# A change to a kernel

A Trainium2 kernel in raw Bass for eight cores. Each change is traced through the code before it is run; then its result is given, and at the end why.

## The inputs

From the reference program:

~~~python
kernel_name = 'mk_perceiver_d2_seqx_r4_91d9c7'
~~~

The reference program's inputs, by name, type and shape, before any split over the cores:

~~~text
x: float32 [4, 64, 1024]
ctx_4096: float32 [4, 1024, 1024]
L0_xattn_x1_scale: float32 [1]
L0_xattn_x1_zp: float32 [1]
L0_xattn_x2_scale: float32 [1]
L0_xattn_x2_zp: float32 [1]
L0_attn_w_qkv: float32 [1536, 1024]
L0_attn_w_o: float32 [1024, 1024]
L0_ffn_weight: float32 [1024, 1024]
L0_ffn_bias: float32 [1024]
L0_ffn_gate_w: float32 [8, 1024]
L0_ffn_in_channel_scale: float32 [8, 1024]
L0_ffn_out_channel_scale: float32 [8, 1024]
L1_xattn_Wq: float32 [1024, 4096]
L1_xattn_Wk: float32 [1024, 512]
L1_xattn_Wv: float32 [1024, 512]
L1_xattn_Wo: float32 [4096, 1024]
L1_attn_w_qkv: float32 [6144, 1024]
L1_attn_w_dense: float32 [1024, 4096]
L1_ffn_gate_qweight: int32 [128, 2752]
L1_ffn_gate_scales: float32 [8, 2752]
L1_ffn_gate_qzeros: int32 [8, 344]
L1_ffn_gate_g_idx: int32 [1024]
L1_ffn_up_qweight: int32 [128, 2752]
L1_ffn_up_scales: float32 [8, 2752]
L1_ffn_up_qzeros: int32 [8, 344]
L1_ffn_up_g_idx: int32 [1024]
L1_ffn_down_qweight: int32 [344, 1024]
L1_ffn_down_scales: float32 [21, 1024]
L1_ffn_down_qzeros: int32 [21, 128]
L1_ffn_down_g_idx: int32 [2752]
~~~

## The kernel

This version passes the check below. Parts that the changes do not touch are left out, as marked.

~~~python
from contextlib import ExitStack
import numpy as np
import concourse.bass as bass
from concourse import mybir
F32 = mybir.dt.float32
BF16 = mybir.dt.bfloat16
I32 = mybir.dt.int32
U8 = mybir.dt.uint8
ALU = mybir.AluOpType
ACT = mybir.ActivationFunctionType
AX = mybir.AxisListType.X
CORES = 8
P = 128
B, S, D = 4, 64, 1024
HALF = D // 2
KT = D // P
# ... lines 17 to 24 left out
KTX = NKX // P + 1
# ... lines 26 to 28 left out
INTER, PACK = 2752, 8
RI = INTER // PACK
RB = [(0, 128), (128, 128), (256, RI - 256)]
IQ = INTER // 4
PIECES = [(0, 512), (512, IQ - 512)]
S3W = IQ + PIECES[1][1]
GROUPS = 8, INTER // 128
ND = 24
NS = 288
SOWN = S // 2
SMALL = 16 * 11
STREAM = [("ctxT0", 1), ("kvx", 4), ("ctx", 4), ("ctxT1", 1), ("q0", 4), ("kv0", 2), ("ctxT2", 1), ("wo0", 4),
# ... lines 41 to 68 left out
def build(nc, a, y_d):
    with ExitStack() as ctx:
        def sb(name, shape, dt):
            return ctx.enter_context(nc.sbuf_tensor(name, shape, dt))
        def sems(names):
            return [ctx.enter_context(nc.semaphore(n)) for n in names.split()]
        V, A, M, G = nc.vector, nc.scalar, nc.tensor, nc.gpsimd
# ... lines 76 to 83 stand in the diff
        own = sb("own", [P, S], F32)
        mask = sb("mask", [P, S], F32)
        st = sb("st", [P, 192], F32)
        ring = sb("ring", [P, NF, CH], F32)
        region_a = sb("region_a", [P, 24576], BF16)
        region_b = sb("region_b", [P, 17920], BF16)
        region_c = sb("region_c", [P, 19200], BF16)
        stage = sb("stage", [P, 3 * NS], F32)
        ps = ctx.enter_context(nc.psum_tensor("ps", [P, 8, 512], F32))
        class Carve:
            def __init__(self, region, at=0):
                self.at, self.region = at // 2, region
            def __call__(self, n, dt=BF16):
                size = n if dt == BF16 else 2 * n
                r = self.region[:, self.at:self.at + size]
                self.at += size
                assert self.at <= self.region.shape[1], self.at * 2
                return r if dt == BF16 else r.bitcast(dt)
# ... lines 102 to 107 left out
        def bank(i, n=1):
            return ps[:, i:i + n, :].rearrange("p b c -> p (b c)")
        def half(h):
            return slice(64 * h, 64 * h + 64)
        w_in = sems(" ".join(f"w_in{i}" for i in range(NF)))
        w_first = sems("w_first0 w_first1")
        split_hi_done, split_lo_done, w_used = sems("split_hi_done split_lo_done w_used")
        const_in, small_in, x_in, pads_set = sems("const_in small_in x_in pads_set")
        dve_step, = sems("dve_step")
# ... lines 117 to 133 left out
        ln_stat, ln_swapped, ln_var, ln_std, ln_rows, x_new = sems("ln_stat ln_swapped ln_var ln_std ln_rows x_new")
        tr_done, tr_act, tr_dve = sems("tr_done tr_act tr_dve")
# ... lines 136 to 151 left out
        def ln_finish(k):
            V.wait_ge(ln_std, k + 1)
            dchain(V.reciprocal(rstd, std))
            V.tensor_scalar(ln[:], x[:], mean_var[:, 0:1], rstd, ALU.subtract, ALU.mult).then_inc(ln_rows, 1)
        TURN_BANKS = ((0, 2), (0, 1), (0, 2), (0, 1), (0, 1), (6, 7))
        def turn_tensor(n):
            for b in range(4):
                ins = M.transpose(bank(TURN_BANKS[n][b // 2])[:, b % 2 * P:(b % 2 + 1) * P], ln[:, b * P:(b + 1) * P], ident[:])
# ... lines 160 to 165 left out
        def turn_scalar(n):
            A.wait_ge(tr_done, 2 * n + 1)
            A.copy(blocks_of(xT[:], 0, 2), turned(bank(TURN_BANKS[n][0]), 2)).then_inc(tr_act, 1)
        def turn_vector(n):
            V.wait_ge(tr_done, 2 * n + 2)
            V.tensor_copy(blocks_of(xT[:], 2, 2), turned(bank(TURN_BANKS[n][1]), 2)).then_inc(tr_dve, 1)
# ... lines 172 to 174 left out
        def xT_of(k):
            return xT[:, k, :]
        par = column(4)
        rcp1, rcp2, ss = column(1), column(1), column(1)
        par_ready, q1_rows, code_act, code_done = sems("par_ready q1_rows code_act code_done")
        ca = Carve(region_a)
        wkv = [ca(KT * D).rearrange("p (k n) -> p k n", k=KT) for _ in range(2)]
        ctxT = [ca(2 * CH).rearrange("p (s k n) -> p s k n", s=2, k=KT) for _ in range(2)]
        cb = Carve(region_b)
        kx = [cb(KVX * NKX).rearrange("p (h c) -> p h c", h=KVX) for _ in range(2)]
        vx = [cb(KTX * KVX * HDX).rearrange("p (t c) -> p t c", t=KTX) for _ in range(2)]
        kv_done, kv_hi, kv_lo = sems("kv_done kv_hi kv_lo")
# ... lines 187 to 195 left out
        def split_hi(name, i, halves=(0, 1)):
# ... lines 197 to 199 left out
            for h in halves:
# ... lines 201 to 205 left out
                A.copy(split_target(name, i)[0][:, c], slot(g)[:, c]).then_inc(split_hi_done, 1)
        def split_lo(name, i, halves=(0, 1)):
            g = split_chunk(name, i)
            hi, lo = split_target(name, i)
            for h in halves:
                V.wait_ge(split_hi_done, SPLIT_AT[g, h])
                c = slice(h * CH // 2, (h + 1) * CH // 2)
                V.tensor_tensor(lo[:, c], slot(g)[:, c], hi[:, c], ALU.subtract).then_inc(split_lo_done, 1)
        def kv_steps(n, ks):
            c, r = n // 4, n % 4
            out = kv_bank(n)
            for k in ks:
                for pi, (a_, w) in enumerate(PAIRS):
                    f, l = k == 0 and pi == 0, k == KT - 1 and pi == 2
# ... lines 220 to 240 left out
        def kv_scalar(n):
            A.wait_ge(kv_done, n + 1)
            A.copy(*kv_target(n, 0)).then_inc(kv_hi, 1)
        def kv_vector(n):
            V.wait_ge(kv_hi, n + 1)
            dst, src = kv_target(n, 1)
            V.tensor_tensor(dst, src, kv_target(n, 0)[0], ALU.subtract).then_inc(kv_lo, 1)
        c1 = Carve(region_c)
# ... lines 249 to 263 left out
        (rot_done, v_ready, qk_turned, q_act, k_act, k_dve, sc_done0, sm_in, sm_exp, probs_ready, pt_done0, pt_act0,
         pt_dve0, av_done0, av_act0, av_dve0) = sems(
# ... lines 266 to 269 left out
        scales0 = c1(2 * D, F32).rearrange("p (a c) -> p a c", a=2)
        gate0 = c1(KT * 8, F32).rearrange("p (k e) -> p k e", k=KT)
        routeT = c1(P, F32)
        route, rt_max, rt_sum = column(8), column(1), column(1)
        (sign_done, xh_done, route_done, route_in, route_exp, route_ready, routeT_done, routeT_ready, scales_done, scaled,
         oscale_kept) = sems("sign_done xh_done route_done route_in route_exp route_ready routeT_done routeT_ready "
                             "scales_done scaled oscale_kept")
        c3 = Carve(region_c)
        qx = [c3(HX * S).rearrange("p (h t) -> p h t", h=HX) for _ in range(2)]
        qrow3 = [c3(HALF, F32) for _ in range(2)]
        krow3 = c3(HALF, F32)
        lat = c3(UNITS * S, F32).rearrange("p (n c) -> p n c", c=S)
        ca5 = Carve(region_a)
        qw = ca5(2 * INTER, I32).rearrange("p (m n) -> p m n", m=2)
        hot = ca5(2 * PACK * P)
        assert ca5.at <= 2 * KT * D
        ca3 = Carve(region_a, ca5.at * 2)
        probx = [ca3(NKX, F32) for _ in range(2)]
        at_hot3 = ca3.at
        pTx = [ca3(KTX * P).rearrange("p (t c) -> p t c", t=KTX) for _ in range(2)]
        orow = [ca3(P, F32) for _ in range(2)]
        ox = ca3(HX * S, F32).rearrange("p (h t) -> p h t", h=HX)
        FFN_C = c3.at * 2 + 2304
        TURN_QX = (0, 1, 5, 1)
        mx, nmax, den, rden = (column(2) for _ in range(4))
        esum = column(4).rearrange("p (u c) -> p u c", u=2)
        mx_lat = column(UNITS)
        (xl_done, qrow_done, trq_done, qx_hi, qx_lo, latkv_done, latv_hi, latv_lo, krow_ready, trk_done, latk_hi,
         latk_lo, lat_done, lat_kept, lat_max, sx_done, mx_step, den_step, nmax_ready, ex_done, px_done, px_hi,
         px_lo, pv_done, o_ready, ot_done, ox_done) = sems(
            "xl_done qrow_done trq_done qx_hi qx_lo latkv_done latv_hi latv_lo krow_ready trk_done latk_hi "
# ... lines 301 to 305 left out
        c4 = Carve(region_b)
        qrow1 = [c4(HALF, F32) for _ in range(2)]
        krow1 = c4(HALF, F32)
        qT1 = [c4(8 * S, F32).rearrange("p (h t) -> p h t", h=8) for _ in range(2)]
        kT1 = c4(KV1 * S, F32).rearrange("p (h t) -> p h t", h=KV1)
        AT_V1 = c4.at * 2
        v1 = c4(KV1 * HD1, F32).rearrange("p (j c) -> p j c", j=KV1)
        prob1 = [c4(4 * S, F32).rearrange("p (i c) -> p i c", i=4) for _ in range(2)]
        pT1 = [c4(2 * P, F32).rearrange("p (i c) -> p i c", i=2) for _ in range(2)]
        att1 = c4(H1 * S, F32).rearrange("p (h t) -> p h t", h=H1)
        (krow1_ready, trk1_done, kT1_ready, v1_ready, qrow1_ready, trq1_done, qT1_ready, sc_done1, sm_in1, sm_exp1,
         probs1, pt_done1, pT1_ready, av_done1, att1_ready) = sems(
            "krow1_ready trk1_done kT1_ready v1_ready qrow1_ready trq1_done qT1_ready sc_done1 sm_in1 sm_exp1 "
            "probs1 pt_done1 pT1_ready av_done1 att1_ready")
        WD_BANK = 4
        cc5 = Carve(region_c, FFN_C)
# ... lines 322 to 329 stand in the diff
        hotT = cc6((2 * PACK + ND) * 32, F32).rearrange("p (c g) -> p c g", g=32)
        szd = cc6(D, F32)
        szd3 = szd.rearrange("p (c j) -> p c j", j=PACK)
        zd = cc6(D // PACK, I32)
        assert cc6.at * 2 <= FFN_C
# ... lines 335 to 346 stand in the diff
        gT, iota = sb("gT", [P, n_tables], I32), sb("iota", [P, 32], F32)
        spread_of, level = sb("spread_of", [P, 96], F32), column(4)
        gTf, gTn = column(n_tables), column(n_tables)
        qw_in, qd_in, part_in_a, part_in_b, part_step, ffn_in = sems("qw_in qd_in part_in_a part_in_b part_step ffn_in")
        identh_set, hot3_set, hot_done, hot_act, s3_set, zeros_set, rows_set = sems(
            "identh_set hot3_set hot_done hot_act s3_set zeros_set rows_set")
        xj_done, xj_act, xj_dve, xs_done, xs_ready, scale_spread, code_kept, scale_kept, weight_vec, weight_pool, unpacked, gu_used = sems(
            "xj_done xj_act xj_dve xs_done xs_ready scale_spread code_kept scale_kept weight_vec weight_pool unpacked gu_used")
        sil_done, h_done, ht_done, ht_act, ht_dve, hs_done, hs_ready, y_done, y_ready, out_done = sems(
            "sil_done h_done ht_done ht_act ht_dve hs_done hs_ready y_done y_ready out_done")
        UNIT_ITEMS = [(e + 2 * b, m, q) for m in range(2) for e in range(2) for b in range(4) for q in range(3)]
        DOWN_ITEMS = [(e + 2 * b, rb) for e in range(2) for rb in range(3) for b in range(4)]
# ... lines 359 to 365 stand in the diff
            return ring[:, g, o:o + 1024]
        def w_pair(i):
            return w_slot(i).rearrange("p (h n) -> p h n", h=2)
        def w_four(i):
            w = PIECES[1][1]
            return w_slot(i)[:, 0:4 * w].rearrange("p (b i n) -> p b i n", b=2, i=2)
        POOL_FIRST = 12
# ... lines 373 to 379 stand in the diff
            return 6 if VEC_NO[i] % 2 == 0 else 0
        def pools_below(i):
            return sum(k < i for k in POOL_UNITS)
        def vecs_below(i):
            return i - pools_below(i)
        def made(eng, i):
            if i in POOL_NO:
                eng.wait_ge(weight_pool, POOL_NO[i] + 1)
# ... lines 388 to 394 stand in the diff
                (q0, w), code = PIECES[q // 2], (codes[m] if j % 2 else qw[:, m, :]).bitcast(U8)
                if q < 2:
# ... lines 397 to 403 stand in the diff
            if i < NP and i % 3 == 2:
                return pair[:, :, 0:2 * PIECES[1][1]].rearrange("p b (i n) -> p b i n", i=2)
            return pair if i < NP else pair[0:RB[DOWN_ITEMS[i - NP][1]][1]]
        def pool_rows(i):
            return P if i < NP else RB[DOWN_ITEMS[i - NP][1]][1]
        def group_rows(m):
            return slice(64 * m, 64 * m + GROUPS[0])
        def gu_bank(m, q):
            return bank(((4, 5), (2, 3))[m][q])
        def tile(c):
            return slice(SOWN * c, SOWN * (c + 1))
        def down_tile(u):
            j, rb = DOWN_ITEMS[u]
            return 3 * j + rb, RB[rb][1], j % 2 * 3 + rb, j // 2
# ... lines 418 to 428 left out
        def _(sp):
# ... lines 430 to 437 left out
            for g, h in FIRST_HALVES:
                c = slice(h * CH // 2, (h + 1) * CH // 2)
                sp.dma_start(slot(g)[:, c], a["stream"][g][:, c]).then_inc(w_in[g] if h else w_first[g], 16)
            sp.dma_start(x[:], a["x"]).then_inc(x_in, 16)
            for dst, src in ((ident[:], "ident"), (swap[:], "swap"), (par, "small")):
                sp.dma_start(dst, a[src]).then_inc(const_in, 16)
            for g in range(2, FIRST["q0"]):
                load(g)
            for dst, src in ((mask[:], "mask"), (rope.rearrange("p a c -> p (a c)"), "rope"), (blockmask, "blockmask"),
# ... lines 447 to 449 left out
                sp.dma_start(dst, a[src]).then_inc(small_in, 16)
            for g in range(FIRST["q0"], FIRST["k1"] + NF):
# ... lines 452 to 456 left out
            for dst, src in ((szd[0:32], a["s_d"]), (zd[0:32], a["z_d"])):
                sp.dma_start(dst, src).then_inc(ffn_in, 16)
# ... lines 459 to 461 left out
            for dst, src in ((qd[:, 0:2], a["qd"][0:256].rearrange("(r p) n -> p r n", p=P)),
                             (qd[0:RI - 256, 2], a["qd"][256:RI])):
                sp.dma_start(dst, src).then_inc(qd_in, 16)
# ... lines 465 to 468 left out
        def _(_g):
# ... lines 470 to 472 left out
            G.tensor_copy(identh[:], ident[:]).then_inc(identh_set, 1)
# ... lines 474 to 483 left out
            for i, (src, c, n) in enumerate(parts):
# ... lines 485 to 491 left out
                dst = (s3_all if src == "s3_gu" else s3d)[:, c:c + n]
                d = int(src == "s3_d")
                second, third = level[:, d:d + 1], level[:, 2 + d:3 + d]
                step(G.tensor_scalar(dst, f, second, None, ALU.mult))
                step(G.tensor_tensor(rest, f, dst, ALU.subtract))
                step(G.tensor_scalar(dst, rest, third, None, ALU.mult))
                step(G.tensor_tensor(rest, rest, dst, ALU.subtract))
                step(G.tensor_scalar(dst, rest, 1.0, None, ALU.mult))
            G.engine_nop().then_inc(s3_set, 1)
            for n, i in enumerate(POOL_UNITS):
                if i < NW:
                    G.wait_ge(w_used, USE_NO[LAST + i // 2])
                elif i - NW < NP:
                    G.wait_ge(gu_used, i - NW + 1)
                G.wait_ge(code_kept, n + 1)
                G.wait_ge(scale_kept, n + 1)
                rows = pool_rows(i)
                G.tensor_tensor(w_slot(i)[0:rows], code_sb[n % 2][0:rows], scale_sb[n % 2][0:rows], ALU.mult
                                ).then_inc(weight_pool, 1)
        @block.tensor
        def _(_m):
            for k in range(KT):
                M.wait_ge(split_lo_done, SPLIT_AT[FIRST["kvx"] + k // 2, k % 2])
                for n in range(4):
                    ins = kv_steps(n, (k,))
                    if k == KT - 1:
# ... lines 518 to 593 left out
            M.transpose(bank(0)[0:8, 0:P], route, ident[:]).then_inc(routeT_done, 1)
# ... lines 595 to 647 left out
            M.wait_ge(xl_done, 1)
# ... lines 649 to 675 left out
            def turn_out(n):
# ... lines 677 to 679 left out
                M.transpose(out_block, orow[n % 2], ident[:]).then_inc(ot_done, 1)
# ... lines 681 to 686 left out
            for n in range(UNITS):
# ... lines 688 to 701 left out
                for kt in range(KTX):
                    rows = 64 if kt == KTX - 1 else P
                    for pi, (a_, w) in enumerate(PAIRS):
                        ins = M.matmul(pv_block, pTx[a_][0:rows, kt, :], vx[w][0:rows, kt, (n // 4) * P:(n // 4 + 1) * P],
# ... lines 706 to 718 left out
            for i in range(4):
                ins = M.transpose(bank(5)[:, i * P:(i + 1) * P], krow1[:, i * P:(i + 1) * P], ident[:])
# ... lines 721 to 730 left out
            def queries1(b, c0, n):
                for c in range(c0, c0 + n):
                    landed(M, FIRST["q1"] + 4 * b + c)
                    natural_chunk("q1", 4 * b + c, 2, lambda k: xT_of(k % KT), bank(2 + b % 2), c == 0, c == 3)
                    for i in tables_after(4 * b + c):
                        turn_tables(i)
            def turn_queries1(b):
# ... lines 738 to 741 left out
                for i in range(4):
                    ins = M.transpose(bank(5)[:, i * P:(i + 1) * P], qrow1[b % 2][:, i * P:(i + 1) * P], ident[:])
# ... lines 744 to 751 left out
            def turn_probs1(b):
                M.wait_ge(probs1, b + 1)
                for i in range(2):
                    ins = M.transpose(bank(6 + b % 2)[:, 256 + i * P:256 + (i + 1) * P],
                                      prob1[b % 2][:, 2 * i:2 * i + 2, :].rearrange("p h c -> p (h c)"), ident[:])
# ... lines 757 to 789 left out
            def expand(i):
                if i in POOL_NO:
                    if POOL_NO[i] >= 1:
                        M.wait_ge(scale_kept, POOL_NO[i])
                    if i == GATE_FREE:
                        M.wait_ge(sil_done, 2)
                elif VEC_NO[i] >= 2:
                    M.wait_ge(weight_vec, VEC_NO[i] - 1)
                b = expand_bank(i)
                if i < NP:
                    j, m, q = UNIT_ITEMS[i]
                    table = slice((m * PACK + j) * P, (m * PACK + j + 1) * P)
                    for part in range(2 if q == 2 else 1):
                        w = PIECES[q // 2][1]
                        c0 = (PIECES[1][0] if q == 2 else 0) + part * w
                        for h in range(2):
                            r = slice(64 * (q % 2) + 32 * h, 64 * (q % 2) + 32 * h + 3 * GROUPS[0])
                            ins = M.matmul(bank(b + h)[:, part * w:(part + 1) * w], hot[r, table], s3[r, m, c0:c0 + w],
                                           start=True, stop=True, skip_group_check=True)
                else:
                    t, rows, _, _ = down_tile(i - NP)
                    for h in range(2):
                        r = slice(64 * h, 64 * h + 3 * GROUPS[1])
                        ins = M.matmul(bank(b + h)[0:rows, :], hotd[r, t * P:t * P + rows], s3d[r, :], start=True, stop=True,
                                       skip_group_check=True)
                ins.then_inc(scale_spread, 1)
            def keep_warm(out, n):
                for _ in range(n):
                    M.matmul(out, identh[:], hot[:, 0:out.shape[1]], start=True, stop=True, skip_group_check=True)
            dense(7, 1)
            M.wait_ge(hot_act, HOT_TURNS)
            M.wait_ge(s3_set, 1)
            M.wait_ge(att1_ready, 8)
            for c in range(8, 16):
                dense(c, 1)
                for i in range(2 * (c - 8), 2 * (c - 7)):
                    expand(i)
# ... lines 827 to 830 left out
            for j in range(PACK):
# ... lines 832 to 835 left out
                if j % 4 == 3:
                    ins.then_inc(xj_done, 1)
            for i in range(NW - 2, NW):
                expand(i)
            M.wait_ge(xj_act, 1)
            M.wait_ge(xj_dve, 1)
            M.wait_ge(rows_set, 1)
            for m in range(2):
                for j in range(PACK):
# ... lines 845 to 851 stand in the diff
                M.wait_ge(zeros_set, 3)
                for c in range(4):
                    M.matmul(gu_bank(m, q)[tile(c), 0:w], xs_sb[group_rows(m), :],
# ... lines 855 to 863 stand in the diff
                if q == 1:
                    made(M, t - 1)
                made(M, t)
                if t == 2:
                    M.wait_ge(xs_ready, 2)
                if t == NP // 2 + 1:
                    M.wait_ge(scale_kept, pools_below(GATE_FREE))
                if t % 24 in (13, 17):
                    zero_products(m, q - 1)
                for c in range(4):
                    w = w_four(t)[:, c % 2, c // 2] if q == 2 else w_pair(t - 1 + c // 2)[:, c % 2]
# ... lines 875 to 893 stand in the diff
                M.matmul(down_block[tile(c)], own[:, tile(c // 2)], x[:, c % 2 * 256:(c % 2 + 1) * 256],
                         start=True, stop=False, skip_group_check=True)
            for u in range(ND):
                t, rows, n, c = down_tile(u)
                ins = M.matmul(hs_block, hotT[0:rows, 2 * PACK + t, :], hT[0:rows, n, tile(c)],
                               start=(u == 0), stop=(u == ND - 1), skip_group_check=True)
# ... lines 900 to 908 stand in the diff
                             w_slot(NP + u)[0:rows, d * 256:(d + 1) * 256], start=False, stop=False, skip_group_check=True)
            M.wait_ge(hs_ready, 1)
            for d in range(4):
                ins = M.matmul(down_block[tile(d)], hs_sb[0:32, :], szd[0:32, d * 256:(d + 1) * 256],
                               start=False, stop=True, skip_group_check=True)
            ins.then_inc(y_done, 1)
        @block.scalar
        def _(_a):
# ... lines 917 to 941 left out
            for h in range(2):
                A.copy(vblk[half(h), :, h * HD0:(h + 1) * HD0],
# ... lines 944 to 946 left out
            A.copy(qT0, bank(0)).then_inc(q_act, 1)
# ... lines 948 to 959 left out
            A.copy(pT0[:, 0:4, :], bank(0).rearrange("p (i c) -> p i c", i=4)).then_inc(pt_act0, 1)
            A.wait_ge(av_done0, 1)
            A.copy(xT[:, 0:4, :], bank(2)[:, 0:256].rearrange("p (j c) -> p j c", j=4)).then_inc(av_act0, 1)
# ... lines 963 to 970 left out
            A.copy(oscale, bank(2)).then_inc(oscale_kept, 1)
            turn_scalar(3)
            kv_scalar(13)
            ln_root(3)
            turn_scalar(4)
# ... lines 976 to 982 stand in the diff
                    A.wait_ge(trq_done, b - 1)
                A.copy(qrow3[b % 2], bank(2 + b % 2)).then_inc(qrow_done, 1)
            def queries_hi(b):
                A.wait_ge(trq_done, b + 1)
                A.copy(blocks_of(qx[0][:, 8 * b:8 * b + 8, :], 0, 4), turned(bank(TURN_QX[b]), 4)).then_inc(qx_hi, 1)
            def latents_kept(h):
                A.wait_ge(lat_done, h + 1)
                A.copy(lat[:, 8 * h:8 * h + 8, :], bank(4).rearrange("p (n c) -> p n c", c=S)).then_inc(lat_kept, 1)
            query_rows(0)
            A.wait_ge(latkv_done, 1)
            A.copy(vx[0][0:S, KTX - 1, :], bank(4)[0:S]).then_inc(latv_hi, 1)
            A.copy(krow3[64:128], bank(4)[64:128]).then_inc(krow_ready, 1)
# ... lines 995 to 998 left out
            A.copy(kx[0][:, :, C:NKX], bank(5)[:, 0:KVX * S].rearrange("p (h c) -> p h c", h=KVX)).then_inc(latk_hi, 1)
# ... lines 1000 to 1006 left out
            def out_columns(n):
                A.wait_ge(ot_done, n + 1)
                A.copy(ox[:, 2 * n:2 * n + 2, :], out_block.rearrange("p (h t) -> p h t", h=2)).then_inc(ox_done, 1)
# ... lines 1010 to 1019 left out
            for n in range(UNITS):
                for q in range(3):
                    A.wait_ge(px_done, 3 * n + q + 1)
                    k = 1 if q == 2 else 4
                    rows = 64 if q == 2 else P
                    if q == 2 and n >= 1:
                        out_columns(n - 1)
                    A.copy(pTx[0][0:rows, 4 * q:4 * q + k, :], key_block(q).rearrange("p (k c) -> p k c", k=k)
# ... lines 1028 to 1034 left out
            A.copy(krow1, bank(0)).then_inc(krow1_ready, 1)
            A.wait_ge(w_used, used("v1", 4))
            for o in range(2):
                A.copy(v1[half(o), 0:4, :], bank(1)[half(0)].rearrange("p (i c) -> p i c", i=4)).then_inc(v1_ready, 1)
            A.wait_ge(trk1_done, 1)
            A.copy(blocks_of(kT1, 0, 4), turned(bank(5), 4)).then_inc(kT1_ready, 1)
            def query_rows1(b):
                A.wait_ge(w_used, used("q1", 4 * b + 4))
                A.copy(qrow1[b % 2], bank(2 + b % 2)).then_inc(qrow1_ready, 1)
            def tables_kept(c):
                for i in tables_after(c):
                    A.wait_ge(hot_done, i + 1)
                    A.copy(hot_target(i), bank(HOT_BANK)).then_inc(hot_act, 1)
            def query_columns1(b):
                A.wait_ge(trq1_done, b + 1)
                A.copy(blocks_of(qT1[b % 2], 0, 4), turned(bank(5), 4)).then_inc(qT1_ready, 1)
            query_rows1(0)
            query_columns1(0)
            for b in range(4):
# ... lines 1054 to 1062 left out
                A.copy(pT1[b % 2], bank(6 + b % 2)[:, 256:512].rearrange("p (i c) -> p i c", i=2)).then_inc(pT1_ready, 1)
# ... lines 1064 to 1066 left out
                for o in range(2):
                    heads = att1[:, 8 * b:8 * b + 8, :].rearrange("p (i o e) t -> p o i (e t)", o=2, e=2)[:, o]
                    A.copy(heads, bank(o)[:, 0:256].rearrange("p (i c) -> p i c", i=2)).then_inc(att1_ready, 1)
            def keep_codes(i):
                n = POOL_NO[i]
                A.wait_ge(unpacked, unpackings(i))
                if n >= 2:
                    A.wait_ge(weight_pool, n - 1)
                A.copy(code_sb[n % 2][0:pool_rows(i)].rearrange("p (b n) -> p b n", b=2), operands(i)[1]).then_inc(code_kept, 1)
            def keep_scale(i):
                n = POOL_NO[i]
                A.wait_ge(scale_spread, i + 1)
                A.copy(scale_sb[n % 2][0:pool_rows(i)].rearrange("p (b n) -> p b n", b=2), scale_of(i)).then_inc(scale_kept, 1)
            for i in POOL_UNITS[0:2]:
                keep_codes(i)
                keep_scale(i)
            ln_root(5)
            A.wait_ge(xj_done, 1)
            A.copy(xT[:, 0:4, 0:SOWN], bank(4)[:, 0:P].rearrange("p (j t) -> p j t", j=4)).then_inc(xj_act, 1)
            A.activation(mx_lat[:, 0:1], mx_lat[:, 0:1], ACT.Silu)
            for i in POOL_UNITS[2:]:
                if i == GATE_FREE:
                    for q, (q0, w) in enumerate(PIECES):
                        A.wait_ge(gu_used, NP // 2 - 1 + q)
                        A.activation(sil[:, q0:q0 + w], gu_bank(0, q)[:, 0:w], ACT.Silu).then_inc(sil_done, 1)
                if i == min(k for k in POOL_UNITS if k >= NP + EARLY):
                    A.wait_ge(ht_done, 1)
                    A.copy(hT[:, 0:4, :], bank(2).rearrange("p (n c) -> p n c", n=4)).then_inc(ht_act, 1)
# ... lines 1095 to 1097 left out
            A.copy(ln[:, 0:256], down_block).then_inc(y_ready, 1)
        @block.vector
        def _(_v):
# ... lines 1101 to 1108 left out
            V.tensor_tensor(ss, par[:, 0:1], par[:, 2:3], ALU.mult).then_inc(par_ready, 1)
# ... lines 1110 to 1116 left out
            dchain(V.tensor_scalar(ln[:], ln[:], rcp1, par[:, 1:2], ALU.mult, ALU.add))
            dchain(V.tensor_scalar(ln[:], ln[:], 0.0, 255.0, ALU.max, ALU.min))
            dchain(V.tensor_scalar(ln[:], ln[:], MAGIC, -MAGIC, ALU.add, ALU.add))
            V.tensor_scalar(ln[:], ln[:], par[:, 1:2], None, ALU.subtract).then_inc(q1_rows, 1)
            def context_codes(c):
# ... lines 1122 to 1124 left out
                V.tensor_scalar(w, w, -MAGIC, par[:, 3:4], ALU.add, ALU.subtract).then_inc(code_done, 1)
# ... lines 1126 to 1134 left out
            V.scalar_tensor_tensor(out=x[:], in0=bank(1), scalar=ss, in1=x[:], op0=ALU.mult, op1=ALU.add
# ... lines 1136 to 1144 left out
            def rotated(src, dst, rot, n, out, repeats):
                src, dst, rot = (t.rearrange("p (h c) -> p h c", c=HD0) for t in (src, dst, rot))
                f = HD0 // 2
                p = src.shape[0]
                dchain.mark(V.tensor_tensor(dst, src, rope[0:p, 0:1, :].to_broadcast([p, n, HD0]), ALU.mult))
                dchain.mark(V.tensor_tensor(rot[:, :, 0:f], src[:, :, f:HD0], rope[0:p, 1:2, 0:f].to_broadcast([p, n, f]),
                                            ALU.mult))
                dchain(V.tensor_tensor(rot[:, :, f:HD0], src[:, :, 0:f], rope[0:p, 1:2, f:HD0].to_broadcast([p, n, f]),
                                       ALU.mult))
                V.tensor_tensor(out.rearrange("p (h r c) -> p h r c", h=n, r=repeats),
                                dst.unsqueeze(2).to_broadcast([p, n, repeats, HD0]),
# ... lines 1156 to 1161 left out
            for lo, hi, n_groups in ((0, 2 * PACK, GROUPS[0]), (2 * PACK, n_tables, GROUPS[1])):
                g, below = gTf[:, lo:hi], gTn[:, lo:hi]
                dchain(V.tensor_scalar(below, g, 0.0, float(n_groups), ALU.is_lt, ALU.mult))
                dchain(V.tensor_tensor(g, g, below, ALU.add))
                dchain(V.tensor_scalar(g, g, 0.0, float(n_groups - 1), ALU.max, ALU.min))
            V.wait_ge(w_used, used("q0", 4))
# ... lines 1168 to 1172 left out
            for i in range(4):
                V.tensor_scalar(kblk[:, 4:8, i, :], bank(4)[:, 0:256].rearrange("p (j c) -> p j c", j=4),
                                blockmask[:, i:i + 1], None, ALU.mult).then_inc(k_dve, 1)
            kv_vector(7)
            def softmax(scores, prob, n, scale, done, arrived, exp_sem, ready, count):
                m, t = sm_max[:, 0:n], sm_sum[:, 0:n]
                V.wait_ge(done, count)
                dchain(V.scalar_tensor_tensor(out=prob, in0=scores.rearrange("p (h c) -> p h c", c=S), scalar=scale,
                                              in1=mask[:].unsqueeze(1).to_broadcast([P, n, S]), op0=ALU.mult, op1=ALU.add))
                dchain(V.tensor_reduce(m, prob, AX, ALU.max))
                V.tensor_tensor(prob, prob, m.unsqueeze(2).to_broadcast([P, n, S]), ALU.subtract).then_inc(arrived, 1)
# ... lines 1184 to 1186 left out
                V.tensor_tensor(prob, prob, t.unsqueeze(2).to_broadcast([P, n, S]), ALU.mult).then_inc(ready, 1)
# ... lines 1188 to 1193 left out
            V.tensor_copy(xT[:, 4:8, :], bank(3)[:, 0:256].rearrange("p (j c) -> p j c", j=4)).then_inc(av_dve0, 1)
            def sign_chunk(c):
# ... lines 1196 to 1200 left out
                V.scalar_tensor_tensor(out=slot(g), in0=slot(g), scalar=0.0, in1=sign_less, op0=ALU.is_gt, op1=ALU.subtract
# ... lines 1202 to 1219 left out
            V.tensor_scalar(route, bank(1)[:, 0:8], rt_max, None, ALU.subtract).then_inc(route_in, 1)
# ... lines 1221 to 1223 left out
            V.tensor_scalar(route, route, rt_sum, None, ALU.mult).then_inc(route_ready, 1)
# ... lines 1225 to 1229 left out
            V.tensor_tensor(ln[:], ln[:], bank(1), ALU.mult).then_inc(scaled, 1)
# ... lines 1231 to 1234 left out
            dchain(V.tensor_tensor(oscale, bank(3), oscale, ALU.mult))
            V.tensor_tensor(x[:], x[:], oscale, ALU.add).then_inc(x_new, 1)
            V.wait_ge(x_new, 3)
            ln_stats(3)
            ln_moments(3)
            ln_finish(3)
            kv_vector(13)
# ... lines 1242 to 1248 stand in the diff
                V.tensor_tensor(q[1], turned(bank(TURN_QX[b]), 4), q[0], ALU.subtract).then_inc(qx_lo, 1)
            V.wait_ge(latv_hi, 1)
            V.tensor_tensor(vx[1][0:S, KTX - 1, :], bank(4)[0:S], vx[0][0:S, KTX - 1, :], ALU.subtract).then_inc(latv_lo, 1)
            kv_vector(15)
            queries_lo(0)
            V.wait_ge(latk_hi, 1)
            V.tensor_tensor(kx[1][:, :, C:NKX], bank(5)[:, 0:KVX * S].rearrange("p (h c) -> p h c", h=KVX),
                            kx[0][:, :, C:NKX], ALU.subtract).then_inc(latk_lo, 1)
# ... lines 1257 to 1264 left out
            def negated(n):
                s = n % 2
                V.wait_ge(mx_step, n + 1)
                V.tensor_scalar(nmax[:, s:s + 1], mx[:, s:s + 1], mx_lat[:, n:n + 1], -SCX, ALU.max, ALU.mult
# ... lines 1269 to 1279 left out
            for n in range(UNITS):
                s = n % 2
                for q in range(3):
                    V.wait_ge(px_hi, 3 * n + q + 1)
                    k = 1 if q == 2 else 4
                    rows = 64 if q == 2 else P
                    V.tensor_tensor(pTx[1][0:rows, 4 * q:4 * q + k, :], key_block(q).rearrange("p (k c) -> p k c", k=k),
                                    pTx[0][0:rows, 4 * q:4 * q + k, :], ALU.subtract).then_inc(px_lo, 1)
# ... lines 1288 to 1295 left out
                V.tensor_scalar(orow[s], pv_block, rden[:, s:s + 1], None, ALU.mult).then_inc(o_ready, 1)
# ... lines 1297 to 1307 left out
            def zero_points(src, dst, rows, n):
                V.wait_ge(ffn_in, 96)
                z = codes[0][rows, 0:n]
                for j in range(PACK):
                    dchain(V.tensor_scalar(z, src[rows, 0:n], 4 * j, 15, ALU.logical_shift_right, ALU.bitwise_and))
                    s = dst[rows, j * RI:(j + 1) * RI] if dst is sz else dst[rows, :, j]
                    dchain(V.scalar_tensor_tensor(out=s, in0=z, scalar=1.0, in1=s, op0=ALU.add, op1=ALU.mult))
# ... lines 1315 to 1318 left out
            for b in range(4):
# ... lines 1320 to 1324 left out
                elif b < 3:
                    zero_points(zc, sz, group_rows(b - 1), RI)
                else:
                    zero_points(zd, szd3, slice(0, 32), D // PACK)
            V.wait_ge(hot_done, HOT_TURNS)
            V.wait_ge(qw_in, 16)
            for m in range(2):
                V.tensor_scalar(codes[m], qw[:, m, :], 4, 0x0F0F0F0F, ALU.logical_shift_right, ALU.bitwise_and
                                ).then_inc(unpacked, 1)
# ... lines 1334 to 1350 stand in the diff
                if i < NW:
                    V.wait_ge(w_used, USE_NO[LAST + i // 2])
                elif i - NW < NP:
                    V.wait_ge(gu_used, i - NW + 1)
                V.wait_ge(scale_spread, i + 1)
                out, code = operands(i)
                V.tensor_tensor(out, code, scale_of(i), ALU.mult).then_inc(weight_vec, 1)
            done = [0]
            def make(n):
                for i in range(done[0], done[0] + n):
                    weights_of(i)
                done[0] += n
            make(NW - 4)
            residual(5, bank(WD_BANK), used("wd1", 16))
# ... lines 1365 to 1368 left out
            V.wait_ge(xj_done, 2)
            V.tensor_copy(xT[:, 4:8, 0:SOWN], bank(5)[:, 0:P].rearrange("p (j t) -> p j t", j=4)).then_inc(xj_dve, 1)
            make(NW - done[0])
            V.wait_ge(xs_done, 1)
            for m in range(2):
                V.tensor_scalar(xs_sb[group_rows(m)], xs_block[group_rows(m)], -1.0, None, ALU.mult
                                ).then_inc(xs_ready, 1)
            make(NP - done[0] + EARLY)
# ... lines 1377 to 1383 stand in the diff
            V.wait_ge(hs_done, 1)
            V.tensor_scalar(hs_sb[0:32], hs_block, -1.0, None, ALU.mult).then_inc(hs_ready, 1)
            make(NI - done[0])
def permuted(w):
    g, n = w.shape
    return np.ascontiguousarray(w.reshape(g, n // PACK, PACK).transpose(0, 2, 1).reshape(g, n))
def rows_of(w, rows):
    out = np.zeros((rows, w.shape[1]), w.dtype)
# ... lines 1392 to 1400 left out
def gate_up_bands(s):
    (_, w0), (q1, w1) = PIECES
    first, second = ([s[:, c * IQ + q0:c * IQ + q0 + w] for c in range(4)] for q0, w in ((0, w0), (q1, w1)))
    return bands(32, [[first[0], second[0], second[2]], [first[1], second[1], second[3]], [first[2]], [first[3]]])
def stream_of(f, b):
# ... lines 1406 to 1408 left out
    def blocks(w):
        return [c for i in range(w.shape[1] // D) for c in natural(w[:, i * D:(i + 1) * D])]
    context = f["ctx_4096"][b]
    turned = context.T.reshape(KT, P, 4, 256).transpose(2, 1, 0, 3).reshape(4, P, CH)
# ... lines 1413 to 1415 left out
    parts = {
        "kvx": natural(np.concatenate([f["L1_xattn_Wk"], f["L1_xattn_Wv"]], 1)),
        "ctx": natural(context),
        "q0": natural(w0[:, 0:D]), "kv0": natural(w0[:, D:], 4), "wo0": natural(f["L0_attn_w_o"].T),
# ... lines 1420 to 1425 left out
    return np.ascontiguousarray(np.stack([c for name, _ in STREAM for c in parts[name]]))
def halves(rows):
    return np.ascontiguousarray(rows.reshape(S, 2, HALF).transpose(1, 0, 2).reshape(P, HALF))
def shared_of(f):
# ... lines 1430 to 1434 left out
    rows, keys = np.arange(P), np.arange(S)
# ... lines 1436 to 1439 left out
    return {
        "ident": np.eye(P, dtype=np.float32),
        "swap": np.eye(P, dtype=np.float32)[(rows + S) % P],
        "small": c(np.broadcast_to(np.concatenate([f["L0_xattn_x1_scale"], f["L0_xattn_x1_zp"],
                                                   f["L0_xattn_x2_scale"], f["L0_xattn_x2_zp"]]), (P, 4))),
        "mask": np.where(keys[None, :] <= (rows % S)[:, None], 0.0, -3.0e38).astype(np.float32),
        "rope": c(np.concatenate([rope, rope], 0)),
        "blockmask": (rows[:, None] // HD0 == np.arange(4)[None, :]).astype(np.float32),
        "bias": halves(np.broadcast_to(f["L0_ffn_bias"], (S, D))),
        "scales0": c(np.stack([f["L0_ffn_in_channel_scale"], f["L0_ffn_out_channel_scale"]], 1)),
        "gate0": c(f["L0_ffn_gate_w"].T.reshape(KT, P, 8).transpose(1, 0, 2).reshape(P, KT * 8)),
# ... lines 1451 to 1455 left out
        "level": np.stack([part >= k for k in (1, 2) for part in (rows % 32 // 8, rows % 64 // 21)], 1).astype(np.float32),
# ... lines 1457 to 1460 left out
def inputs_of_cores(inputs):
# ... lines 1462 to 1466 left out
    shared |= {"s_d": rows_of(s, 32), "s3_d": bands(64, [[s[:, 0:HALF]], [s[:, HALF:D]]]),
               "z_d": rows_of(f["L1_ffn_down_qzeros"], 32), "qd": c(f["L1_ffn_down_qweight"])}
    own = []
    for h in range(2):
        mine = SOWN * h + np.arange(SOWN)
        own.append({"own": np.eye(P, dtype=np.float32)[:, np.concatenate([mine, S + mine])].copy()})
    return [shared | batches[core // 2] | own[core % 2] for core in range(CORES)]
def kernel(**inputs):
# ... lines 1475 to 1485 left out
    return np.ascontiguousarray(parts.transpose(0, 1, 3, 2, 4)).reshape(B, S, D)
~~~

## The check

Each version is built for the chip and then run in the instruction-level simulator with its race detector on. The run must end, and the outputs must be finite and agree with the reference within bounds. A version can fail by a data race, a semaphore race, a deadlock, NaN or inf, wrong values, a read of memory that it has not written, or a refusal by the build. The simulator fills memory that was never written with NaN and refuses most reads of bytes that still belong to an earlier tile. The race detector takes semaphore waits and drains, with what follows from them, as order. Queue order serves between TensorE's matmuls and transposes, except in the row-tile case below; on another engine it does not order a compute instruction's write after an earlier compute instruction's read, whatever the distance. It also counts as data races, when nothing orders them, two engines on one PSUM bank and 32-partition quadrant, reads included; two matmuls from different row tiles of one tiling mode into one bank and quadrant; and two Pool instructions in which different Q7 cores both read or both write the same 16 partitions, the cores being counted from each operand's start partition. A wait on an engine's compute instruction covers its earlier compute instructions. Most reads of SBUF or PSUM bytes last written under another tensor's name are refused, padding included.

## Change 1, to the kernel above

~~~diff
--- before.py
+++ after.py
@@ -76,8 +76,8 @@
         x = sb("x", [P, HALF], F32)
         ln = sb("ln", [P, HALF], F32)
         xT = sb("xT", [P, KT, S], F32)
-        xTh = sb("xT_hi", [P, KT, S], BF16)
-        xTl = sb("xT_lo", [P, KT, S], BF16)
+        xT_split = sb("xT_split", [P, 2, KT, S], BF16)
+        xTh, xTl = xT_split[:, 0], xT_split[:, 1]
         ident = sb("ident", [P, P], F32)
         identh = sb("ident_bf16", [P, P], BF16)
         swap = sb("swap", [P, P], F32)
@@ -322,8 +322,9 @@
         s3 = cc5(2 * S3W).rearrange("p (m n) -> p m n", m=2)
         hotd = cc5(ND * P)
         s3d = cc5(HALF)
+        scale_c = cc5(D, F32)
+        at_zc = cc5.at * 2
         zc = cc5(RI, I32)
-        scale_c = cc5(D, F32)
         ca6, cc6 = Carve(region_a, ca5.at * 2), Carve(region_c)
         codes = [ca6(INTER, I32) for _ in range(2)]
         sz = cc6(INTER, F32)
@@ -335,12 +336,12 @@
         cb6 = Carve(region_b)
         qd = cb6(3 * D, I32).rearrange("p (r n) -> p r n", r=3)
         assert cb6.at * 2 <= AT_V1
-        hrow, sil = cb6(IQ, F32), cb6(IQ, F32)
-        hT = cb6(6 * P, F32).rearrange("p (n c) -> p n c", c=P)
+        sil = cb6(IQ, F32)
         xs_sb, hs_sb = cb6(SOWN, F32), cb6(SOWN, F32)
-        codes_d = [cb6(D, I32) for _ in range(2)]
+        codes_d = [cb6(D, I32) for _ in range(3)]
         scale_sb = [scale_c, cb6(D, F32)]
-        code_sb = [cb6(D), stage.bitcast(BF16)[:, 0:D]]
+        code_sb = [xT_split.rearrange("p w k t -> p (w k t)"), Carve(region_c, at_zc)(D)]
+        hT = stage[:, 0:6 * P].rearrange("p (n c) -> p n c", c=P)
         s_in_f, s_rest = [stage[:, i * NS:(i + 1) * NS] for i in range(2)], stage[:, 2 * NS:3 * NS]
         n_tables = 2 * PACK + ND
         hot3 = Carve(region_a, at_hot3 * 2)(n_tables * P)
@@ -359,7 +360,7 @@
         NP, NI = len(UNIT_ITEMS), len(UNIT_ITEMS) + ND
         NW = 2 * NF
         xs_block, down_block, hs_block = bank(5)[:, 256:256 + SOWN], bank(3)[:, 256:512], bank(2)[0:32, 0:SOWN]
-        LEAD, EARLY = 3, 5
+        LEAD, EARLY = 3, 4
         LAST = CHUNKS - NF
         def w_slot(i):
             g, o = (LAST + i % NW // 2) % NF, i % 2 * 1024
@@ -373,7 +374,7 @@
         POOL_UNITS = [i for i in range(POOL_FIRST, NI - 3) if i % 3 == 0]
         POOL_NO = {i: n for n, i in enumerate(POOL_UNITS)}
         VEC_NO = {i: n for n, i in enumerate(i for i in range(NI) if i not in POOL_NO)}
-        GATE_FREE = 39
+        GATE_FREE = 42
         def expand_bank(i):
             if i in POOL_NO:
                 return 2 if i < GATE_FREE else 4
@@ -388,7 +389,7 @@
             else:
                 eng.wait_ge(weight_vec, VEC_NO[i] + 1)
         def unpackings(i):
-            return 2 * UNIT_ITEMS[i][1] + 2 if i < NP else 4 + (i - NP) // 4 + 1
+            return 2 * UNIT_ITEMS[i][1] + 2 if i < NP else 2 * DOWN_ITEMS[i - NP][1] + 6
         def operands(i):
             if i < NP:
                 j, m, q = UNIT_ITEMS[i]
@@ -397,7 +398,7 @@
                     return w_pair(i), code.rearrange("p (c n e) -> p c n e", c=4, e=4)[:, 2 * q:2 * q + 2, q0:q0 + w, j // 2]
                 return w_four(i), code.rearrange("p (i b n e) -> p b i n e", i=2, b=2, e=4)[:, :, :, q0:q0 + w, j // 2]
             j, rb = DOWN_ITEMS[i - NP]
-            code = codes_d[(i - NP) // 4 % 2][0:RB[rb][1]].bitcast(U8)
+            code = (codes_d[rb] if j % 2 else qd[:, rb, :])[0:RB[rb][1]].bitcast(U8)
             return w_pair(i)[0:RB[rb][1]], code.rearrange("p (h n e) -> p h n e", h=2, e=4)[:, :, :, j // 2]
         def scale_of(i):
             pair = ps[:, expand_bank(i):expand_bank(i) + 2, :]
@@ -845,7 +846,18 @@
                     ins = M.matmul(xs_block[group_rows(m)], hotT[:, m * PACK + j, 0:8], xT[:, j, 0:SOWN],
                                    start=(j == 0), stop=(j == PACK - 1), skip_group_check=True)
             ins.then_inc(xs_done, 1)
-            expanded = NW
+            POOL_AHEAD = 3
+            vec_next, pool_next = [NW], [next(i for i in POOL_UNITS if i >= NW)]
+            def expand_below(limit):
+                while vec_next[0] < min(limit, NI) or pool_next[0] < min(limit + POOL_AHEAD, NI - 3):
+                    if vec_next[0] in POOL_NO:
+                        vec_next[0] += 1
+                    elif pool_next[0] < min(limit, vec_next[0]) + POOL_AHEAD and pool_next[0] < NI - 3:
+                        expand(pool_next[0])
+                        pool_next[0] += 3
+                    else:
+                        expand(vec_next[0])
+                        vec_next[0] += 1
             def zero_products(m, q):
                 q0, w = PIECES[q]
                 M.wait_ge(xs_ready, 2)
@@ -855,9 +867,7 @@
                              sz[group_rows(m), c * IQ + q0:c * IQ + q0 + w], start=False, stop=False,
                              skip_group_check=True)
             for t in range(NP):
-                while expanded < min(NP + EARLY, max(NW + 2 + 3 * t // 4, t + LEAD)):
-                    expand(expanded)
-                    expanded += 1
+                expand_below(min(NP + EARLY, max(NW + 2 + 3 * t // 4, t + LEAD)))
                 j, m, q = UNIT_ITEMS[t]
                 if q == 0:
                     continue
@@ -875,19 +885,15 @@
                     ins = M.matmul(gu_bank(m, q - 1)[tile(c), 0:w.shape[1]], xT[:, j, 0:SOWN], w, start=(j == 0),
                                    stop=(j == PACK - 1), skip_group_check=True)
                 ins.then_inc(gu_used, 3 - q)
-            for i in range(expanded, NP + EARLY):
-                expand(i)
+            expand_below(NP + EARLY)
             for n in range(6):
                 jl, (r0, rows) = n // 3, RB[n % 3]
                 end = jl * RI + r0 + rows
                 M.wait_ge(h_done, 2 if n >= 4 or end > PIECES[1][0] else 1)
-                ins = M.transpose(bank(2 + n // 4)[0:rows, n % 4 * P:(n % 4 + 1) * P], hrow[:, end - rows:end], ident[:])
+                ins = M.transpose(bank(2 + n // 4)[0:rows, n % 4 * P:(n % 4 + 1) * P], sil[:, end - rows:end], ident[:])
                 if n in (3, 5):
                     ins.then_inc(ht_done, 1)
-            expanded = NP + EARLY
-            for i in range(expanded, expanded + 2):
-                expand(i)
-            expanded += 2
+            expand_below(NP + EARLY + 2)
             M.wait_ge(ht_act, 1)
             M.wait_ge(ht_dve, 1)
             for c in range(4):
@@ -900,9 +906,7 @@
             ins.then_inc(hs_done, 1)
             for u in range(ND):
                 _, rows, n, c = down_tile(u)
-                while expanded < min(NI, NP + max(EARLY + 2 + 3 * u // 4, u + LEAD)):
-                    expand(expanded)
-                    expanded += 1
+                expand_below(NP + max(EARLY + 2 + 3 * u // 4, u + LEAD))
                 made(M, NP + u)
                 for d in range(4):
                     M.matmul(down_block[tile(d)], hT[0:rows, n, tile(c)],
@@ -976,7 +980,7 @@
             kv_scalar(14)
             A.wait_ge(tr_dve, 5)
             A.wait_ge(tr_act, 5)
-            A.copy(xTh[:], xT[:]).then_inc(xh_done, 1)
+            A.copy(xTh, xT[:]).then_inc(xh_done, 1)
             def query_rows(b):
                 A.wait_ge(w_used, used("wq", 4 * b + 4))
                 if b >= 2:
@@ -1242,7 +1246,7 @@
             turn_vector(4)
             kv_vector(14)
             V.wait_ge(xh_done, 1)
-            V.tensor_tensor(xTl[:], xT[:], xTh[:], ALU.subtract).then_inc(xl_done, 1)
+            V.tensor_tensor(xTl, xT[:], xTh, ALU.subtract).then_inc(xl_done, 1)
             def queries_lo(b):
                 V.wait_ge(qx_hi, b + 1)
                 q = [blocks_of(qx[w][:, 8 * b:8 * b + 8, :], 0, 4) for w in range(2)]
@@ -1334,17 +1338,18 @@
                 V.wait_ge(unpacked, 2 * m + 1)
                 V.tensor_scalar(qw[:, m, :], qw[:, m, :], 0, 0x0F0F0F0F, ALU.logical_shift_right, ALU.bitwise_and
                                 ).then_inc(unpacked, 1)
+            DOWN_UNPACKINGS = [20, 24, 28, 32, 36, 40]
+            def unpack_down(k):
+                if k == 0:
+                    V.wait_ge(qd_in, 32)
+                V.wait_ge(unpacked, 4 + k)
+                r = slice(0, RB[k // 2][1])
+                dst, shift = (qd[r, k // 2, :], 0) if k % 2 else (codes_d[k // 2][r], 4)
+                V.tensor_scalar(dst, qd[r, k // 2, :], shift, 0x0F0F0F0F, ALU.logical_shift_right, ALU.bitwise_and
+                                ).then_inc(unpacked, 1)
             def weights_of(i):
-                u = i - NP
-                if u == 0:
-                    V.wait_ge(qd_in, 32)
-                if u >= 0 and u % 4 == 0:
-                    (j, rb), buf = DOWN_ITEMS[u], codes_d[u // 4 % 2]
-                    if u >= 8:
-                        V.wait_ge(weight_vec, vecs_below(i - 4))
-                        V.wait_ge(code_kept, pools_below(i - 4))
-                    V.tensor_scalar(buf[0:RB[rb][1]], qd[0:RB[rb][1], rb, :], 4 * (j % 2), 0x0F0F0F0F,
-                                    ALU.logical_shift_right, ALU.bitwise_and).then_inc(unpacked, 1)
+                if i in DOWN_UNPACKINGS:
+                    unpack_down(DOWN_UNPACKINGS.index(i))
                 if i in POOL_NO:
                     return
                 V.wait_ge(unpacked, unpackings(i))
@@ -1377,7 +1382,7 @@
             for q, (q0, w) in enumerate(PIECES):
                 V.wait_ge(sil_done, q + 1)
                 V.wait_ge(gu_used, NP - 1 + q)
-                V.tensor_tensor(hrow[:, q0:q0 + w], sil[:, q0:q0 + w], gu_bank(1, q)[:, 0:w], ALU.mult).then_inc(h_done, 1)
+                V.tensor_tensor(sil[:, q0:q0 + w], sil[:, q0:q0 + w], gu_bank(1, q)[:, 0:w], ALU.mult).then_inc(h_done, 1)
             V.wait_ge(ht_done, 2)
             V.tensor_copy(hT[:, 4:6, :], bank(3)[:, 0:2 * P].rearrange("p (n c) -> p n c", n=2)).then_inc(ht_dve, 1)
             make(2)
~~~

### Trace

1. Hunks in order.
 - xTh and xTl become views of one tensor `xT_split`.
 - region_c: `scale_c` now precedes `zc`; `at_zc` is recorded.
 - region_b: `hrow` goes, `codes_d` has three buffers, `code_sb` moves to `xT_split` and to zc's bytes, `hT` moves to `stage`.
 - `EARLY` 5 to 4; `GATE_FREE` 39 to 42.
 - `unpackings` and `operands` use per-rb code tables, even j in place in `qd`.
 - M: `expand_below` replaces the in-order expansion; Pool units are expanded up to `POOL_AHEAD = 3` early.
 - Transposes read `sil`; three more expansion loops are replaced.
 - `xTh`/`xTl` lose their `[:]`.
 - V: `unpack_down` at units 20 to 40; h is computed in place in `sil`.

2. Space in region_c, in bf16 elements. TURN_QX has four entries and each b covers eight heads, so HX = 32; `ox[:, 2 * n:2 * n + 2, :]` gives UNITS = 16. c3 ends at 4096+2048+1024+2048 = 9216, so FFN_C is 10368 elements. S3W = 688+176 = 864. s3 takes 1728, hotd 3072, s3d 512, scale_c 2048: zc starts at 17728 and ends at 18416; `code_sb[1]` ends at 18752. The limit is 19200 and fits. Is zc still live when `code_sb[1]` is written? `keep_codes(15)` waits `unpacked` 2, which V raises after both `zero_points(zc, ...)` calls in program order, and a wait covers earlier V work.

3. Space in region_b: qd 6144, sil 1376, xs_sb and hs_sb 128, codes_d 6144, scale_sb[1] 2048, in all 15840 of 17920. Could the early `scale_sb[1]` (from 13792) touch att1, still being read by `dense`? With KV1 = 8 (AT_V1 = 6144, which the passing assert allows) att1 ends at 13312. It does not overlap. codes_d overlaps att1, but `unpack_down` starts at unit 20, after `residual(5, bank(WD_BANK), used("wd1", 16))`.

4. `code_sb[0]` is 2·8·64 = 1024 = D elements of one tensor, so no foreign name arises. Its writer waits `unpacked` 2, behind V's `V.wait_ge(hot_done, HOT_TURNS)`, a late M event that covers the printed query and latent phases. `hT` needs 768 of stage's 864 columns; its writers wait `ht_done`, raised by M after `M.wait_ge(s3_set, 1)`, which covers Pool's use of stage.

5. Down codes. k = 2rb writes `codes_d[rb]` with shift 4 (odd j); k = 2rb+1 masks `qd` in place (even j). `V.wait_ge(unpacked, 4 + k)` orders each on the one before. `2 * rb + 6` asks for both of that rb: 6, 8, 10. All are issued by unit 40, before unit 48. Nothing overwrites a table later, so dropping the waits on `weight_vec` and `code_kept` that guarded buffer reuse loses nothing. SP's wait before the qd load is among the lines left out.

6. GATE_FREE. M expands units 0 to 15 in the dense loop, then `range(NW - 2, NW)`, which makes NW = 18 if the sequence is contiguous. NP = 48. At t = 24 and 25 the limit is 20+18 = 38, so pools below 41 are expanded: 39 goes to bank 2, below 42. At t = 25 M waits `scale_kept` for ten pools, 12 to 39; `keep_codes(39)` needs only `weight_pool` 8 (unit 33, `gu_used` 16). In M's order pool 42 is first expanded at t = 27 (limit 40), behind the wait for `sil_done` 2. The banks of this part are consistent.

7. The expansion order. Every expand ends in `ins.then_inc(scale_spread, 1)`. Readers still use `V.wait_ge(scale_spread, i + 1)` and `A.wait_ge(scale_spread, i + 1)`. Those values identify unit i only if units are expanded in index order. Does another wait make up for it? By hand, count 18 at the start:
 - t=0, limit 20: expands 18, 21, 19; count 21.
 - t=2, limit 21: expands 20; count 22.
 - t=3, limit 22: skips 21 and expands pool 24, since 24 < 22+3; count 23.
 - t=4, limit 23: expands 22; count 24.
 - t=5, limit 20+15//4 = 23: nothing.
 - t=6, limit 24: expands 23; count 25.

8. Unit 19: V waits count 20, which pool 21 reaches before 19 is expanded. V also waits `gu_used` 19-18+1 = 2, raised at t = 1, after the t = 0 expansion. M completes matmuls in program order, so unit 19 is closed by that wait. Unit 22 waits `gu_used` 5, reached at t = 4, after its expansion in that trip; also closed.

9. Unit 23: 23 % 3 is 2, so it is a V unit. V waits `gu_used` 6, which t = 5 reaches (2 then 1 per trio: 2, 3, 5, 6). It waits `scale_spread` 24, which unit 22 reaches at t = 4. `unpacked` is 2 for m = 0. Unit 23's matmuls are issued only at t = 6. All three waits can therefore be met before `expand(23)` writes its bank pair. M's own wait there, `weight_vec` at `VEC_NO[i] - 1`, concerns the unit two V units earlier in the same banks, not V's read for 23. Nothing orders `V.tensor_tensor(out, code, scale_of(i), ALU.mult)` after the write.

10. Unit 26 repeats it. t = 7 expands 27 (count 26), t = 8 has limit 26 and expands 25 (count 27). V's needs are `gu_used` 9 (t = 8) and count 27; unit 26 is expanded at t = 9. The page on PSUM in the Trainium skill says a TensorE write and a VectorE access in one bank and quadrant at once collide, with no hardware arbitration.

11. Does the changed order deadlock A? `keep_scale(21)` needs 22, reached at t = 2, before `expand(24)` at t = 3 waits for it. `keep_scale(24)` needs 25, reached at t = 6, before `expand(27)` at t = 7. The early trips do not lock. Only M raises `scale_spread`, so this is no semaphore race either.

12. Weighing: layout, unpacking and gate banks hold on the printed lines. The index-valued `scale_spread` waits no longer match the expansion order, and units 23 and 26 have no other edge. On an unlucky schedule stale scales would also give wrong values, but the unordered PSUM write and read comes first. The forecast is a data race between M's expansion of unit 23 and V's read of its bank.

Verdict before the run: it fails with a data race (chance of passing: 7 in 100).

### Result

The version failed with a data race.

~~~text
PsumBankConflict: PSUM bank conflict (core 0): DVE READ(ps) and the earlier PE WRITE(ps) both use PSUM bank 0, partitions 0-31, and nothing orders them: the earlier instruction is PE instruction #2076 and engine DVE is only synchronized with PE instructions through #2073.
Prior Instruction I-2874 :  PE Matmult out=[dt.float32@ps_set+176:[[4096, 128], [1, 176]]] in=[dt.bfloat16@region_c_set+11056:[[19200, 24], [1, 176]], dt.bfloat16@region_a_set+11904:[[24576, 24], [1, 128]]] start_tensor_calc=True stop_tensor_calc=True tile_size=(32, 128) tile_position=(0, 0) 
Current Instruction I-4678 : DVE TensorTensor wait:S[scale_spread]>=24 out=[dt.float32@ring_set+3072:[[18432, 128], [1, 704]]] in=[dt.uint8@region_a_set+28163:[[49152, 128], [2752, 2], [5504, 2], [4, 176]], dt.float32@ps_set:[[4096, 128], [512, 2], [1, 352]]] op=AluOpType.mult  update:S[weight_vec]++1
~~~

## Trying a fix

Step 9 found it. `V.wait_ge(scale_spread, i + 1)` asks 24 for unit 23; unit 22's expansion supplies it, leaving the prior Matmult into bank 0 unordered. Each reader needs its unit's position in M's order; `keep_scale` has the same slip. Recording inside `expand` covers both.

~~~diff
--- before.py
+++ after.py
@@ -376,4 +376,5 @@
         VEC_NO = {i: n for n, i in enumerate(i for i in range(NI) if i not in POOL_NO)}
         GATE_FREE = 42
+        expanded_at = {}
         def expand_bank(i):
             if i in POOL_NO:
@@ -815,4 +816,5 @@
                                        skip_group_check=True)
                 ins.then_inc(scale_spread, 1)
+                expanded_at[i] = len(expanded_at) + 1
             def keep_warm(out, n):
                 for _ in range(n):
@@ -1080,5 +1082,5 @@
             def keep_scale(i):
                 n = POOL_NO[i]
-                A.wait_ge(scale_spread, i + 1)
+                A.wait_ge(scale_spread, expanded_at[i])
                 A.copy(scale_sb[n % 2][0:pool_rows(i)].rearrange("p (b n) -> p b n", b=2), scale_of(i)).then_inc(scale_kept, 1)
             for i in POOL_UNITS[0:2]:
@@ -1358,5 +1360,5 @@
                 elif i - NW < NP:
                     V.wait_ge(gu_used, i - NW + 1)
-                V.wait_ge(scale_spread, i + 1)
+                V.wait_ge(scale_spread, expanded_at[i])
                 out, code = operands(i)
                 V.tensor_tensor(out, code, scale_of(i), ALU.mult).then_inc(weight_vec, 1)
~~~

Unit 23 now waits for 25, the count its own expansion raises, and pool 21 for 20. M's waits name only units expanded earlier, so no cycle appears; the last slots, reused by units 66 to 71, are expanded after their old readers. The table needs the tensor block traced first, which the instruction numbers I-2874 and I-4678 support. The remaining risk is a hidden fault in the moved buffers. Chance of passing: 85 in 100.

The patched version passed the check.

The changed lines make each reader wait for its own unit's place in M's order, and the run reported neither this race nor a fault in the moved buffers; it was not run on a chip. The patch cures the fault and gives up nothing of the change: pools are still expanded ahead, with no added wait. Both printed readers of `scale_spread` now use the recorded place. Only V's wait was too low. Pools are expanded early, so a pool's place never exceeds its index plus one: the old `keep_scale` wait was never too low, and its change is not what removes the reported race; but `keep_scale(39)` asked for 40 while M, at 39, waits at t = 25 for `scale_kept` of that pool, a cycle that this change removes. The two changed waits were not tested separately.

## Why change 1 failed

The deciding rule comes from the message and the check: two engines on one PSUM bank and quadrant need an order, reads included. A count names an item only if the items raise it in that sequence. Before the change, `expand(expanded)` with `expanded += 1` kept index order, so `i + 1` named unit i.

A chip could be harmed too (not run): the Trainium skill's PSUM page says such a collision raises an error and mostly returns wrong data to the reader; a read wholly before the write would take stale scales.

The trace in hindsight. The forecast was right, by the true cause. Steps 7 and 9 decided it, and their counts hold.

Step 10 is false in one place: "unit 26 is expanded at t = 9". At t = 9 the limit is 20 + 27//4 = 26, so nothing is expanded; unit 26 comes at t = 10. The gap it describes remains, wider.

Step 6's doubt about NW is settled: the printed ring row of 18432 and output offset 3072 fit nine chunks of 2048, so NW = 18. Step 3 is false where it says att1 ends at 13312 and does not overlap: `v1[half(o), 0:4, :]` takes the 512 columns of `bank(1)` as four heads, so HD1 = 128 and, with its KV1 = 8, att1 ends at 14336, past 13792. The overlap does no harm, because `keep_scale(15)`, the first writer of `scale_sb[1]`, waits for unit 15's expansion, which M issues after `dense(15, 1)`. Step 3 also guessed KV1 = 8 and step 4 leaned on left-out producers; the failure tests neither, though the patched version keeps both layouts and passes.

To carry over. When a change reorders the producers that share one counting semaphore, recheck every wait that uses an item's index as its count: run the new order by hand, find the items whose count is reached before the item itself is issued, and ask of each whether another wait still orders its reader, as `gu_used` does for units 19 and 22 but not for 23.
